# A change to a kernel

A Trainium2 kernel in Tile. Each change is traced through the code before it is run; then its result is given, and at the end why.

## The inputs

From the reference program:

~~~python
kernel_name = 'mk_sandwich_d1_jaxref_r4_2d3a0d'
~~~

The reference program's inputs, by name, type and shape:

~~~text
L0_attn_x: float32 [4, 1024, 512]
L0_attn_Wq: float32 [512, 512]
L0_attn_Wv: float32 [512, 512]
L0_attn_Wo: float32 [512, 512]
L0_attn_Wg: float32 [512, 512]
L0_attn_ln_gamma: float32 [512]
L0_attn_ln_beta: float32 [512]
L0_attn_beta: float32 [16]
L0_ffn_gate_w: float32 [512, 1536]
L0_ffn_up_w: float32 [512, 1536]
L0_ffn_down_w: float32 [1536, 512]
L0_ffn_gate_scale: float32 [1536]
L0_ffn_up_scale: float32 [1536]
L0_ffn_down_scale: float32 [512]
~~~

## The kernel

This version passes the check below. Parts that the changes do not touch are left out, as marked.

~~~python
import math
from contextlib import ExitStack
import concourse.bass as bass
import concourse.tile as tile
from concourse import mybir
from concourse.bass import ds, ts
from concourse.masks import make_identity
from concourse._compat import with_exitstack
F32 = mybir.dt.float32
I32 = mybir.dt.int32
F32R = mybir.dt.float32r
F8 = mybir.dt.float8e4
# ... lines 13 to 38 left out
):
    nc = tc.nc
    NT, D = x.shape
    I = gate_w.shape[1]
    NC = D // P
    NI = I // P
    TB = 512
    NS = TB // P
# ... lines 47 to 49 left out
    const = ctx.enter_context(tc.tile_pool(name="const", bufs=1))
    wpool = ctx.enter_context(tc.tile_pool(name="weights", bufs=1))
    xpool = ctx.enter_context(tc.tile_pool(name="x", bufs=2 * NS))
# ... lines 53 to 55 left out
    dram = ctx.enter_context(tc.tile_pool(name="dram", bufs=2 * NS, space=bass.MemoryType.DRAM))
# ... lines 57 to 68 left out
    def load_x(t, s, queues):
        xt = xpool.tile([P, D], F32, tag="x", name=f"x_{t}_{s}")
        w = D // len(queues)
        for h, queue in enumerate(queues):
            queue.dma_start(xt[:, ts(h, w)], x[ds(t * TB + s * P, P), ts(h, w)])
        return xt
    x_first = [load_x(0, s, [sp, act]) for s in range(NS)]
    def load_const(src, cols, name, queue=None):
        t = const.tile([P, cols], F32, tag=name, name=name)
        (queue or sp).dma_start(t, src)
        return t
    def load_square(src, name):
        w = wpool.tile([P, NC, D], F32, tag=name, name=name)
        v = src.rearrange("(c p) f -> p c f", p=P)
        for h in range(2):
            sp.dma_start(w[:, 2 * h : 2 * h + 2, :], v[:, 2 * h : 2 * h + 2, :])
        return w
    beta_sb = load_const(beta, NC, "beta_sb", act)
    wv_sb = load_square(wvT, "wv_sb")
    wq_sb = load_square(wqT, "wq_sb")
    gate_sb = wpool.tile([P, NC, I], F32R, tag="gate_sb", name="gate_sb")
    up_sb = wpool.tile([P, NC, I], F32R, tag="up_sb", name="up_sb")
    down_sb = wpool.tile([P, NI, D], F32R, tag="down_sb", name="down_sb")
    gate_v = gate_w.rearrange("(c p) f -> p c f", p=P)
    up_v = up_w.rearrange("(c p) f -> p c f", p=P)
    down_v = down_w.rearrange("(c p) f -> p c f", p=P)
    PW = 2 * NC * P
    pieces = []
    for h in range(NI // 2):
# ... lines 98 to 107 stand in the diff
    mean_r = const.tile([P, P], F32R, tag="mean_r", name="mean_r")
    mean_w = mean_r.bitcast(F32)
    dve.memset(mean_w, 1.0 / D)
    eps_sb = const.tile([P, 1], F32, tag="eps_sb", name="eps_sb")
    dve.memset(eps_sb, EPS)
    nhalf = const.tile([P, NS], F32, tag="nhalf", name="nhalf")
    dve.memset(nhalf, -0.5)
    carry = const.tile([P, NC], F32, tag="carry", name="carry")
    over = const.tile([P, len(pieces)], F32, tag="over", name="over")
    total = const.tile([P, 1], F32, tag="total", name="total")
    lam = const.tile([P, NC], F32, tag="lam", name="lam")
    act.activation(lam[:, 0:1], eps_sb, AF.Exp)
    def decay():
        act.activation(lam, beta_sb, AF.Exp, scale=-math.log(2.0))
        dve.tensor_scalar(lam, lam, -1.0, 1.0, ALU.mult, ALU.add)
        dve.tensor_scalar(lam, lam, TINY, 1.0, ALU.max, ALU.min)
    def scratch(n):
        t = big.tile([P, 4, PW], F32, tag=f"x1n{n}", name=f"scr_{n}")
        return [t[:, j, :] for j in range(4)]
    s0, s1 = scratch(0), scratch(1)
    eighths = [s1[3].bitcast(F8)[:, ts(k, PW)] for k in range(2)]
    parts = s0 + s1[:3]
    places = [n if n < 4 else 4 + (n - 4) % 3 for n in range(len(pieces))]
    freed_by = [
        max((m for m in range(n) if places[n] == places[m]), default=None)
        for n in range(len(pieces))
# ... lines 134 to 142 stand in the diff
        for m in range(n + 1, len(pieces)):
            if freed_by[m] == n:
                load_piece(m)
    def round_weights():
        for n in range(len(pieces)):
# ... lines 148 to 154 stand in the diff
                eighth = eighths[n % 2]
# ... lines 156 to 162 stand in the diff
    def rounds(n):
        for _ in range(n):
            next(rounding, None)
    def pass_over():
        dve.reduce_sum(total, over, mybir.AxisListType.X)
        dve.tensor_scalar(total, total, 0.0, None, ALU.mult)
        bits = total.bitcast(I32)
        dve.tensor_scalar(bits, bits, 0x7F800000, None, ALU.bitwise_and)
        column = dram.tile([P, 1], I32, tag="beyond", name="beyond", bufs=1)
        sp.dma_start(column, bits)
        yield
        row = work.tile([P, TB], I32, tag="ret", name="row")[0:1, :P]
        sp.dma_start(row, column.rearrange("p o -> o p"))
        yield
        dve.tensor_reduce(bits[0:1], row, mybir.AxisListType.X, ALU.max)
        sp.dma_start(flag, bits[0:1])
        yield
    passing = pass_over() if flag is not None else iter(())
    def stats(src, mv):
        st = small.tile([P, 6], F32, tag="st", name="st")
        dve.bn_stats(st, src)
        dve.bn_aggr(mv, st)
    def rstd_in_place(var, n):
        pool.tensor_scalar(var, var, EPS, 1.0, ALU.add, ALU.mult)
        pool.tensor_tensor(var, var, nhalf[:, :n], ALU.pow)
    def moments(src):
        mv = small.tile([P, 2], F32, tag="mv", name="mv")
        stats(src, mv)
        rstd_in_place(mv[:, 1:2], 1)
        return mv
    def center_scale(dst, src, mv):
        dve.tensor_scalar(dst, src, mv[:, 0:1], mv[:, 1:2], ALU.subtract, ALU.mult)
# ... lines 195 to 207 left out
    def in_order(bank):
        return bank.rearrange("p (u k) -> p k u", k=2)
    def project(po, w, col, parts, tokens=slice(None)):
        out = po.rearrange("p (g j) -> p g j", j=Q) if len(parts[0].shape) == 4 else po
        for c in range(NC):
            for h, part in enumerate(parts):
# ... lines 214 to 216 left out
                pe.matmul(
                    to, w[:, c, ts(col, P)], row,
                    start=(c == 0 and h == 0), stop=(c == NC - 1 and h == len(parts) - 1),
                )
    homes = {"pa0": ps_a, "pa1": ps_a, "pf": ps_f, "pd0": ps_d, "pd1": ps_d, "pd2": ps_d, "pd3": ps_d}
    pa_turn = [1]
    def ps_tile(name, home="pa"):
# ... lines 224 to 226 left out
        elif home[:2] == "pa":
            pa_turn[0] = int(home[2])
        return homes[home].tile([P, TB], F32, tag=home, name=name)
    def turn(src, name, home="pa"):
        pt = ps_tile(name, home).rearrange("p (c j) -> p c j", c=NC)
        for c in range(NC):
            pe.transpose(pt[:, c, :], src[:, ts(c, P)], ident)
        return pt
    def turn_by_blocks(dst, src, tag, name):
# ... lines 236 to 238 left out
        for b in range(NQ):
            sp.dma_start(
                m[:, b].rearrange("(a i) c j -> i a (c j)", a=NQ),
                t[ts(b, Q)].rearrange("i a c j -> i a (c j)"),
# ... lines 243 to 254 left out
    class Splitter:
# ... lines 256 to 264 left out
        def new_slots(self):
# ... lines 266 to 268 left out
            pairs.append(down_sb[:, NI - 2 : NI, :])
# ... lines 270 to 272 left out
        def copy(self, n):
            k, c = units[n]
            parts = operands.setdefault((k, c), {})
            parts["top"] = dram.tile([P, D], F32, tag=f"top_{k}{c}", name=f"dtop_{k}{c}", bufs=1)
            if k == "o":
                sp.dma_start(parts["top"], woT[ts(c, P), :])
            else:
                src = self.inputs[k].rearrange("(c p) f -> p c f", p=P)[:, :, ts(c, P)]
                sp.dma_start(self.by_chunk(parts["top"]), src)
        def load(self, k):
            w = wpool.tile([P, NC, D], F32R, tag=f"w{k}_sb", name=f"w{k}_units")
            for c in range(NC):
                sp.dma_start(w.bitcast(F32)[:, :, ts(c, P)], self.by_chunk(operands[k, c]["top"]))
            self.raw[k] = w
        def split(self, n):
            k, c = units[n]
            if k == "o":
                w, top = wo_parts["top"].bitcast(F32)[:, c], self.room[n % 2]
                low, diff = wo_parts["low"][:, c], top
            else:
                w, top = self.raw[k].bitcast(F32)[:, :, ts(c, P)], self.by_chunk(self.room[n % 2])
                low, diff = self.slot_of[k, c] = self.slots[len(self.slot_of) % len(self.slots)]
            dve.tensor_scalar(top.bitcast(I32), w.bitcast(I32), TOP_MASK, None, ALU.bitwise_and)
            dve.tensor_tensor(low, w, top, ALU.subtract)
            dve.scalar_tensor_tensor(diff, top, -LOW, low.bitcast(F32), ALU.mult, ALU.add)
            act.activation(low, low.bitcast(F32), AF.Copy, scale=1.0 / LOW)
            self.at_work[n] = {"diff": diff} if k == "o" else {"diff": diff, "low": low}
        def store(self, n):
            k, c = units[n]
            for part, ap in self.at_work.pop(n).items():
                t = dram.tile([P, D], F32, tag=f"{part}_{k}{c}", name=f"d{part}_{k}{c}", bufs=1)
                operands.setdefault((k, c), {})[part] = t
                sp.dma_start(t if k == "o" else self.by_chunk(t), ap if k == "o" else ap.bitcast(F32))
        def part(self, k, c, part):
            if part == "top":
                return self.raw[k][:, :, ts(c, P)]
            return self.slot_of[k, c][("low", "diff").index(part)]
        def keep(self, n):
            k, c = units[n]
            if c == 0:
                room = big.tile([P, 2, NC, D], F32R, tag="x1n0", name="wo_parts")
                wo_parts["top"], wo_parts["low"] = room[:, 0], room[:, 1]
# ... lines 315 to 324 stand in the diff
            for what in self.times.get(when, "").split():
                if what == "r":
                    self.new_room()
                else:
                    do[what[0]](int(what[1:]))
    RING = 4
    fetched, taken, done = [0], [0], [-RING]
    rings = []
    def fetch_weights(count=1):
        done[0] += count
        while fetched[0] < min(done[0] + RING, len(stream)):
            n = fetched[0]
            k, c, part = stream[n]
            if n == 0:
                rings.append(wpool.tile([P, RING, D], F32R, tag="wv_sb", name="w_ring"))
            sp.dma_start(rings[0].bitcast(F32)[:, n % RING], operands[k, c][part])
            fetched[0] += 1
    def next_unit(*what):
        n = taken[0]
        assert stream[n] == what, (stream[n], what)
        taken[0] += 1
        return rings[0][:, n % RING]
    gaps = {
        -2: [("begin", "v", 0)], -1: [("end", "v", 0), ("begin", "v", 1)],
        0: [("end", "v", 1)], 1: [("begin", "v", 2)], 2: [("end", "v", 2), ("begin", "v", 3)],
        3: [("end", "v", 3)], 4: [("begin", "q", 0)], 5: [("end", "q", 0), ("begin", "q", 1)],
        6: [("end", "q", 1)], 7: [("begin", "q", 2)], 8: [("end", "q", 2), ("begin", "q", 3)],
        9: [("end", "q", 3)], 10: [("begin", "g", 0)], 12: [("end", "g", 0)],
        13: [("begin", "g", 1)], 14: [("end", "g", 1)], 15: [("begin", "g", 2)],
        16: [("end", "g", 2)], 17: [("begin", "g", 3)], 18: [("end", "g", 3)],
# ... lines 355 to 359 left out
    class Retention:
# ... lines 361 to 364 left out
        def __init__(self, t, xt=None):
            self.t = t
            self.xt = xt or [load_x(t, s, [sp]) for s in range(NS)]
            self.mv = small.tile([P, NS, 2], F32, tag="mv4", name=f"mv4_{t}", bufs=2)
# ... lines 369 to 376 left out
        def stats(self, s):
            stats(self.xt[s], self.mv[:, s, :])
        def rstd(self, s=None):
            if s is None:
                rstd_in_place(self.mv[:, :, 1], NS)
            else:
                rstd_in_place(self.mv[:, s, 1:2], 1)
        def load_again(self):
            self.xt = [load_x(self.t, s, [sp]) for s in range(NS)]
        def new_xnT(self):
            if self.passes and not self.fast:
                home = down_sb[:, NI // 2 : NI // 2 + NC, :]
                self.xnT = home.rearrange("p a (g c j) -> p (a g) c j", c=NC, j=Q)
                self.low, self.diff = (w[:, :, I // 2 : I // 2 + TB] for w in (gate_sb, up_sb))
            else:
                kind = F32R if self.fast else F32
                self.xnT = big.tile([P, TB // Q, NC, Q], kind, tag="xnT", name=f"xnT_{self.t}")
            self.by_chunk = self.xnT.rearrange("p g c j -> p c g j")
        def shift(self):
            mean, rstd = self.mv[:, :, 0], self.mv[:, :, 1]
            pool.tensor_scalar(mean, mean, -1.0, 1.0, ALU.mult, ALU.mult)
            pool.tensor_tensor(mean, mean, rstd, ALU.mult)
        def norm_x(self, s, shifted=False):
            if self.fast:
                mean, rstd = self.mv[:, s, 0:1], self.mv[:, s, 1:2]
                act.activation(self.xt[s], self.xt[s], AF.Identity, bias=mean, scale=rstd)
                self.x1n[s] = self.xt[s]
                return
            xn = work.tile([P, D], F32, tag="tok", name=f"xn_{self.t}_{s}", bufs=4)
            if shifted:
                mean, rstd = self.mv[:, s, 0:1], self.mv[:, s, 1:2]
                act.activation(xn, self.xt[s], AF.Identity, bias=mean, scale=rstd)
            else:
                center_scale(xn, self.xt[s], self.mv[:, s, :])
            self.x1n[s] = xn
        def turn_x(self, s, home="pa"):
            self.ptx[s] = turn(self.x1n.pop(s), f"ptx_{self.t}_{s}", home)
        def keep_x(self, s, copy=act.copy):
            copy(self.by_chunk[:, :, ts(s, NQ)], self.ptx.pop(s).rearrange("p c (b j) -> p c b j", j=Q))
        def cut_x(self, s):
            x = self.ptx.pop(s)
            self.top[s] = top = work.tile([P, NC, P], F32, tag="tok", name=f"top_{self.t}_{s}", bufs=4)
            dve.tensor_scalar(top.bitcast(I32), x.bitcast(I32), TOP_MASK, None, ALU.bitwise_and)
            act.copy(self.by_chunk[:, :, ts(s, NQ)], top.rearrange("p c (b j) -> p c b j", j=Q))
            dve.tensor_tensor(self.low[:, :, ts(s, P)], x, top, ALU.subtract)
        def part_x(self, s):
            low = self.low[:, :, ts(s, P)].bitcast(F32)
            dve.scalar_tensor_tensor(
                self.diff[:, :, ts(s, P)], low, -1.0 / LOW, self.top.pop(s), ALU.mult, ALU.add
            )
        def flip_x(self, s):
            if s == 0:
                self.m = dram.tile([TB, D], F32, tag="turn_x", name=f"mx_{self.t}", bufs=2)
# ... lines 430 to 438 left out
        def store_x(self, s):
            sp.dma_start(self.m[ts(s, P), :], self.flipped.pop(s))
        def send_x(self, s):
            self.flip_x(s)
            self.store_x(s)
        def fetch_x(self, s=None):
            xnT = self.xnT.bitcast(F32)
            tokens, groups = (slice(None), slice(None)) if s is None else (ts(s, 2 * P), ts(s, 2 * P // Q))
            for a in range(NQ):
                sp.dma_start(
                    xnT[ts(a, Q), groups].rearrange("p g c j -> p g (c j)"),
                    self.m[tokens, ts(a, P)].rearrange("(g i) f -> i g f", i=Q),
                )
        def quarter(self, part, k):
            n = TB // Q // NS
            if part is self.xnT:
                return self.by_chunk[:, :, ts(k, n)]
            return part[:, :, ts(k, P)].rearrange("p c (g j) -> p c g j", j=Q)
        def low_of(self, k):
            if k == 0:
                self.low = wpool.tile([P, NC, TB], F32R, tag="wo_sb" if self.t > FAST else "wq_sb", name=f"low_{self.t}")
            if self.t == FAST and k < 2:
                if k == 0:
                    self.tops = work.tile([P, 2, D], F32, tag="xn", name=f"tops_{self.t}", bufs=1)
                top = self.tops[:, k, :]
            elif self.t > FAST and k == NS - 1:
                top = work.tile([P, 2, D], F32, tag="xn", name=f"top_{self.t}_{k}", bufs=1)[:, 0, :]
            elif k == NS - 2:
                top = work.tile([P, D], F32, tag="rstd", name=f"top_{self.t}_{k}", bufs=1)
            else:
                top = work.tile([P, D], F32, tag="ret", name=f"top_{self.t}_{k}")
            self.top[k] = top = top.rearrange("p (c g j) -> p c g j", c=NC, j=Q)
            x = self.quarter(self.xnT, k)
            dve.tensor_scalar(top.bitcast(I32), x.bitcast(I32), TOP_MASK, None, ALU.bitwise_and)
            dve.tensor_tensor(self.quarter(self.low, k), x.bitcast(F32), top, ALU.subtract)
        def diff_of(self, k):
# ... lines 475 to 477 left out
            dve.scalar_tensor_tensor(
                self.quarter(self.diff, k), low, -1.0 / LOW, self.top.pop(k), ALU.mult, ALU.add
            )
        def pass_of(self, bank, k, c, part):
            if self.fast:
                w = next_unit(k, c, part).rearrange("p (c f) -> p c f", c=NC)
            else:
                w = splitter.part(k, c, part)
# ... lines 486 to 495 left out
        def begin(self, k, c, home):
# ... lines 497 to 499 left out
            act.activation(bank, bank, AF.Copy, scale=1.0 + LOW)
        def end(self, k, c):
            bank = self.bank.pop((k, c))
            self.pass_of(bank, k, c, "diff")
            bank = in_order(bank)
            if k == "v":
# ... lines 506 to 508 left out
                for h in range(2):
                    y = self.y[:, c, ts(h, H)]
                    dve.tensor_tensor_scan(
                        y, lam[:, c : c + 1].to_broadcast([P, H]), bank[:, h], start,
                        ALU.mult, ALU.add,
# ... lines 514 to 516 left out
            elif k == "q":
                y = self.y
                yc = y[:, c, :].rearrange("p (h f) -> p h f", h=2)
                dve.tensor_tensor(yc, bank, yc, ALU.mult)
                if c == 0:
                    self.sum = work.tile([P, TB], F32, tag="rstd", name=f"ysum_{self.t}", bufs=1)
                elif c == 1:
# ... lines 524 to 528 left out
        def gap(self, n):
            for what, k, c in gaps.get(n, ()):
                if what == "end":
                    self.end(k, c)
                else:
                    self.begin(k, c, f"pa{c % 2}")
        def mid(self, c):
# ... lines 536 to 543 left out
        def cut_y(self, *chunks):
            for c in chunks:
# ... lines 546 to 549 left out
                act.copy(self.y_top[c], top)
        def rest_of_y(self):
            self.y_diff = big.tile([P, NC, TB], F32R, tag="y", name=f"y_diff_{self.t}")
            for c in range(NC):
                dve.scalar_tensor_tensor(
                    self.y_diff[:, c, :], self.y_low[:, c, :].bitcast(F32), -1.0 / LOW,
                    self.y_top[c].bitcast(F32), ALU.mult, ALU.add,
# ... lines 557 to 560 left out
        def o_pass(self, part, s):
# ... lines 562 to 568 left out
            for c in range(NC):
# ... lines 570 to 575 left out
                pe.matmul(
                    as_read(self.po[s]), y[c][:, ts(s, P)], in_turn(w),
                    start=part == "top" and c == 0, stop=True, skip_group_check=True,
                )
                if part == "diff" and s == NS - 1:
                    fetch_weights()
            if part == "low":
                act.activation(self.po[s], self.po[s], AF.Copy, scale=1.0 + LOW)
# ... lines 584 to 587 left out
        def scan(self, c):
            self.ret[c] = ret = work.tile([P, TB], F32, tag="ret", name=f"ret_{self.t}_{c}")
            first = (self.t * TB) % seq == 0
            dve.tensor_tensor_scan(
# ... lines 592 to 595 left out
                ALU.mult,
# ... lines 597 to 603 left out
        def y_of(self, c):
            if c == 0:
                self.y = big.tile([P, NC, TB], F32, tag="y", name=f"y_{self.t}")
                self.sum = work.tile([P, TB], F32, tag="rstd", name=f"ysum_{self.t}", bufs=1)
            y = self.y
            dve.tensor_tensor(y[:, c, :], self.pq.pop(c), self.ret.pop(c), ALU.mult)
            if c == 1:
                pool.tensor_tensor(self.sum, y[:, 0, :], y[:, 1, :], ALU.add)
            elif c > 1:
                pool.tensor_tensor(self.sum, self.sum, y[:, c, :], ALU.add)
        def halves(self):
            self.hi, self.lo = (
                work.tile([P, TB], F32R, tag="ret", name=f"half_{self.t}") for _ in range(2)
            )
            act.copy(self.hi, self.sum)
            dve.tensor_tensor(self.lo, self.sum, self.hi, ALU.subtract)
# ... lines 620 to 625 left out
        def mean(self):
            self.mu = ps_tile(f"mu_{self.t}", "pa1" if self.fast else "pa")
            self.average(self.mu)
        def center_y(self):
            y = self.y
            self.sum = work.tile([P, TB], F32, tag="rstd", name=f"sqsum_{self.t}", bufs=1)
            for c in range(NC):
                dve.tensor_tensor(y[:, c, :], y[:, c, :], self.mu, ALU.subtract)
                if c == 0:
                    act.activation(self.sum, y[:, 0, :], AF.Square)
                else:
                    sq = work.tile([P, TB], F32, tag="ret", name=f"sq_{self.t}_{c}")
                    act.activation(sq, y[:, c, :], AF.Square)
                    pool.tensor_tensor(self.sum, self.sum, sq, ALU.add)
# ... lines 640 to 648 left out
        def rstd_y(self):
            dve.reciprocal(self.column, self.column)
            self.sum = work.tile([P, TB], F32, tag="rstd", name=f"rstd_{self.t}", bufs=1)
# ... lines 652 to 655 left out
        def gate(self, c, home="pa"):
            self.pg[c] = ps_tile(f"pg_{self.t}_{c}", home)
            project(self.pg[c], wg_sb, c, [self.by_chunk])
        def silu(self, c):
            home = big if c == 3 else work
            tag, bufs = ("fuse", 3) if home is big else ("sg", 3)
            self.g[c] = home.tile([P, TB], F32, tag=tag, name=f"g_{self.t}_{c}", bufs=bufs)
            act.activation(self.g[c], self.pg.pop(c), AF.Silu)
        def g_of(self, c, home="pa"):
            self.gate(c, home)
            self.silu(c)
        def scale_y(self, c):
            y = self.y
            dve.scalar_tensor_tensor(
                y[:, c, :], y[:, c, :], gamma_sb[:, c : c + 1], self.sum, ALU.mult, ALU.mult
            )
        def gate_y(self, c):
            y = self.y[:, c, :]
            if self.passes:
                g = self.mid(c)
            else:
                g = self.g.pop(c)
            dve.scalar_tensor_tensor(y, y, lnb_sb[:, c : c + 1], g, ALU.add, ALU.mult)
# ... lines 679 to 681 left out
        def o(self, s, home="pa"):
            self.po[s] = ps_tile(f"po_{self.t}_{s}", home)
            for c in range(NC):
                pe.matmul(
                    self.po[s], self.y[:, c, ts(s, P)], wo_sb[:, c, :],
# ... lines 687 to 690 left out
        def x1_of(self, s):
# ... lines 692 to 694 left out
            if self.fast:
                to, po = to.rearrange("p (k u) -> p k u", k=2), in_order(po)
# ... lines 697 to 714 left out
        def part(self, h, s):
            part = self.x1nT[:, h, :, ts(s, P)]
# ... lines 717 to 719 left out
        def upper_of(self, s):
            act.copy(self.part(0, s), self.pt[s])
# ... lines 722 to 724 left out
    class Ffn:
        def __init__(self, a):
# ... lines 727 to 731 left out
            self.x1, self.d = [], [None] * NS
# ... lines 733 to 736 left out
        def gate(self, i):
            pg = ps_f.tile([P, TB], F32, tag="pf", name=f"pfg_{self.t}_{i}")
            project(pg, gate_sb, i, self.parts)
            self.g[i] = work.tile([P, TB], F32, tag="sg", name=f"gate_{self.t}_{i}", bufs=3)
            act.activation(self.g[i], pg, AF.Silu, scale=gs_sb[:, i : i + 1])
        def up(self, i):
            self.pu = ps_f.tile([P, TB], F32, tag="pf", name=f"pfu_{self.t}_{i}")
            project(self.pu, up_sb, i, self.parts)
        def fuse(self, i):
            g = self.g[i]
            dve.scalar_tensor_tensor(g, self.pu, us_sb[:, i : i + 1], g, ALU.mult, ALU.mult)
            k = i % 7
            if self.last and k > 2:
                f = self.more[(k - 3) // 2][:, (k - 3) % 2, :, :]
            else:
                f = big.tile([P, 2, TB], F32R, tag="fuse", name=f"fuse_{self.t}_{i}", bufs=3)
            act.copy(f[:, 0, :], g)
            self.f[i] = f
        def rest(self, i):
            f = self.f[i]
            dve.tensor_tensor(f[:, 1, :], self.g.pop(i), f[:, 0, :], ALU.subtract)
        def sums(self):
            self.pds = [ps_tile(f"pd_{self.t}_{s}", f"pd{s}") for s in range(NS)]
        def down(self, i, tokens=None):
            f = self.f[i]
            for s in range(NS) if tokens is None else tokens:
                for h in range(2):
                    pe.matmul(
                        as_read(self.pds[s]), in_order(f[:, h, :])[:, s // 2, ts(s % 2, P)],
                        down_sb[:, i, :].rearrange("p (k u) -> p u k", k=2),
                        start=(i == 0 and h == 0), stop=(i == NI - 1 and h == 1),
                    )
        def fetch(self, first=0, last=NS):
            for s in range(first, last):
                x1 = xpool.tile([P, D], F32, tag="x", name=f"x1_{self.t}_{s}")
                sp.dma_start(x1, self.kept[s])
                self.x1.append(x1)
        def scale(self, s):
# ... lines 775 to 781 stand in the diff
            if s is None:
                rstd_in_place(self.mv[:, :, 1], NS)
            else:
                rstd_in_place(self.mv[:, s, 1:2], 1)
        def shift(self):
            mean, rstd = self.mv[:, :, 0], self.mv[:, :, 1]
            pool.tensor_scalar(mean, mean, -1.0, 1.0, ALU.mult, ALU.mult)
            pool.tensor_tensor(mean, mean, rstd, ALU.mult)
        def norm_shifted(self, s):
            mean, rstd = self.mv[:, s, 0:1], self.mv[:, s, 1:2]
            act.activation(self.d[s], self.d[s], AF.Identity, bias=mean, scale=rstd)
        def root(self, s):
            var = self.mv[:, s, 1:2]
            act.activation(var, var, AF.Sqrt, bias=eps_sb)
        def inverse(self, s):
            var = self.mv[:, s, 1:2]
            dve.reciprocal(var, var)
        def norm(self, s, center=center_scale):
            center(self.d[s], self.d[s], self.mv[:, s, :])
        def add(self, s, engine=pool):
            if engine is dve and s == NS - 1:
                return self.add_halves(s)
            engine.tensor_tensor(self.d[s], self.d[s], self.x1[s], ALU.add)
            self.store(s)
        def add_halves(self, s):
            for h, queue in enumerate((sp, act)):
                cols = ts(h, D // 2)
                dve.tensor_tensor(self.d[s][:, cols], self.d[s][:, cols], self.x1[s][:, cols], ALU.add)
                queue.dma_start(out[ds(self.t * TB + s * P, P), cols], self.d[s][:, cols])
        def store(self, s):
            sp.dma_start(out[ds(self.t * TB + s * P, P), :], self.d[s])
# ... lines 813 to 815 left out
    idle = ps_d.tile([P, P], F32, tag="pd0", name="idle")
    splitter = Splitter()
    for n in range(8, 12):
        splitter.copy(n)
    b = Retention(1)
    splitter.load("g")
    wg_sb = splitter.raw["g"].bitcast(F32)
# ... lines 823 to 826 left out
    ds_sb = load_const(down_s.to_broadcast([P, D]), D, "ds_sb")
    splitter.new_room()
    splitter.new_slots()
    a = Retention(0, x_first)
    a.new_xnT()
    warm(14)
    early, later = slice(0, TB // Q // 2), slice(TB // Q // 2, TB // Q)
    a.stats(0)
    a.rstd(0)
    for s in range(NS):
        if s + 1 < NS:
            a.stats(s + 1)
            a.rstd(s + 1)
        a.norm_x(s)
        a.turn_x(s)
        a.keep_x(s)
        if s == 0:
            warm(4)
        if s == 1:
            warm(2)
            a.v(0, "pf", early)
        if s == 3:
            a.v(1, "pf", early)
    decay()
    for n in range(4):
        splitter.copy(n)
    for n in range(2):
        load_piece(n)
    wo_sb = load_square(woT, "wo_sb")
    a.v(0, "pf", later)
# ... lines 857 to 867 stand in the diff
    splitter.store(8)
    a.q(2)
# ... lines 870 to 876 stand in the diff
    for n in range(2, 4):
        load_piece(n)
# ... lines 879 to 926 stand in the diff
    rounds(3)
# ... lines 928 to 936 stand in the diff
    a.o_moments(1)
# ... lines 938 to 952 stand in the diff
    a.upper_of(0)
    a.o_moments(3)
    a.x1_moments(2)
    a.x1_of(3)
    a.x1n_of(2)
    a.rest_of(0)
    b.begin("v", 1, "pf")
    a.turn_x1n(1)
    a.upper_of(1)
    b.end("v", 0)
    splitter.split(5)
    splitter.store(4)
    b.begin("v", 2, "pd0")
    a.rest_of(1)
    b.end("v", 1)
    a.turn_x1n(2)
    a.upper_of(2)
    b.begin("v", 3, "pd1")
    a.x1_moments(3)
    a.x1n_of(3)
    a.rest_of(2)
    b.end("v", 2)
    splitter.split(6)
# ... lines 976 to 982 stand in the diff
    b.end("q", 0)
# ... lines 984 to 998 stand in the diff
        fast = b is not None and b.fast
        for i in range(NI):
            if t > 0 and (t > 1 or i) and not (fast and i == 11):
                (f if i else l).rest((i - 1) % NI)
            if t == 0 and i == 0:
                n = Retention(2)
            if t > 0 and b and i == 0 and t < NB - 2:
                n = Retention(t + 2)
            if l and not n and i == 0:
                l.fetch()
            if n and t and i == 1:
                n.stats(2)
                n.stats(3)
                n.rstd()
                n.shift()
            if l and i == 2:
                for s in range(NS if b else NS // 2):
                    l.scale(s)
            if l and not b and i == 3:
                for s in range(NS // 2, NS):
                    l.scale(s)
            if l and not b and i in (6, 7):
                for s in range(2 * i - 12, 2 * i - 10):
                    l.norm(s)
                    l.add(s)
            if fast and i == 3:
                l.stats(3)
                l.rstd()
                l.shift()
            if t == 0 and i == 4:
                b.z(0)
# ... lines 1030 to 1043 stand in the diff
                n.store_x(2)
                n.store_x(3)
            if n and t and i == 7:
                n.fetch_x(1)
            if fast and i == 8:
                b.o_moments(0)
                b.o_moments(1)
                b.x1_of(0)
                b.x1_of(1)
            if n and t and i == 8:
                n.low_of(0)
                n.low_of(1)
            if fast and i == 2:
                l.stats(0)
            if fast and i == 6:
# ... lines 1059 to 1071 stand in the diff
                b.z(1)
            if t == 0 and i == 5:
                b.z(2)
# ... lines 1075 to 1081 stand in the diff
            if t == 0 and 7 <= i < 9:
                b.move_x1n(i - 7)()
            if t == 0 and 8 <= i < 10:
                b.upper_of(i - 8)
            if t == 0 and 6 <= i < 9:
                b.o_moments(i - 6)
            if fast and i == 9:
                b.x1_moments(0)
                b.x1_moments(1)
                b.x1n_of(0, shift_scale)
                b.x1n_of(1, shift_scale)
                if n:
                    n.diff_of(0)
                    n.diff_of(1)
            if fast and i == 10:
                b.x1_of(2)
                b.x1_of(3)
            f.up(i)
            if n and i == 11:
                n.gap(-2)
# ... lines 1102 to 1107 stand in the diff
                b.o_moments(3)
            if b and i == (11 if t else 10):
                b.x1n_of(3, center_scale)
            if fast and i == 11:
                f.rest(10)
            if t == 0 and i == 10:
                b.upper_of(2)
            if fast and i == 9:
                b.o_moments(2)
                loads = [b.move_x1n(s) for s in range(2)]
            if fast and i == 11:
                for s in range(2):
                    b.upper_of(s)
                    b.rest_of(s)
            if t == 0 and i == 3:
                b.rstd_y()
            if fast and i == 4:
                b.halves()
            if fast and i < 6:
                b.gap(3 * i + 1)
            if n and t and i == 1:
                for s in range(NS):
                    n.norm_x(s)
                n.flip_x(0)
                n.flip_x(1)
            if fast and i == 2:
                l.stats(1)
            if fast and i == 3:
                b.halves()
                l.norm_shifted(0)
                l.norm_shifted(1)
                l.add(0)
                l.add(1)
            if fast and i == 5:
                for c in range(NC):
                    b.scale_y(c)
            if fast and i == 5:
                for s in (2, 3):
                    l.norm_shifted(s)
                    l.add(s)
            if fast and i == 6:
                b.split_y(*range(NC))
            if fast and i == 7:
                b.rest_of_y()
            splitter.at(t, i, "mid")
            if t == NB - 1 and 1 < i < 5:
                next(passing, None)
            if n and t and i == 2:
                l.fetch(0, 2)
            if fast and 7 <= i < 10:
                b.o_gap(3 * i - 20)
            if fast and i == 9:
                for load in loads:
                    load()
                b.o_moments(3)
# ... lines 1163 to 1171 stand in the diff
            if fast and i == 10:
                b.x1_moments(2)
                b.x1_moments(3)
                b.x1n_of(2)
                if n:
# ... lines 1177 to 1202 stand in the diff
            if t == 0 and 8 <= i < 11:
                b.rest_of(i - 8)
            if n and t > 0 and i in (6, 7):
                if i == 6:
# ... lines 1207 to 1215 stand in the diff
            if t == 0 and i == 8:
                fetch_weights(RING)
            if i == f.lag:
                f.sums()
            if f.lag <= i < (NI if b else NI - 1):
                f.down(i - f.lag)
            elif l and i < 2 and (b or i == 0):
                l.down(NI - 2 + i if b else NI - 1)
            if b and not n and i == 11:
                b.turn_x1n(2)
                b.upper_of(2)
                b.rest_of(2)
                b.turn_x1n(3)
                b.upper_of(3)
                b.rest_of(3)
                f.down(NI - 2)
            if n and i == 11:
                if t:
                    b.turn_x1n(2, "pf")
                    b.upper_of(2)
                    b.rest_of(2)
                b.turn_x1n(3, "pf")
                b.upper_of(3)
                b.rest_of(3)
            if fast and i < 3:
# ... lines 1241 to 1243 left out
            if fast and i == 2:
                l.stats(2)
            if fast and i == 3:
                b.mean()
                b.center_y()
# ... lines 1249 to 1261 left out
            splitter.at(t, i, "end")
            if n and t and i == 0:
                n.stats(0)
                n.stats(1)
# ... lines 1266 to 1283 left out
    for s in range(2, NS):
        for i in steps:
            l.down(i, [s])
    for s in range(NS):
        l.scale(s)
        l.stats(s)
# ... lines 1290 to 1293 left out
        l.norm(s, shift_scale if s < NS - 1 else center_scale)
    l.add(NS - 1, dve)
@with_exitstack
def round_exactly(ctx: ExitStack, tc: tile.TileContext, kept, weights, names):
    nc = tc.nc
    const = ctx.enter_context(tc.tile_pool(name="units", bufs=1))
# ... lines 1300 to 1304 left out
    with tc.tile_pool(name="pieces", bufs=3) as pool:
        for src, name in zip(weights, names):
            dst = kept.tile(list(src.shape), F32, tag=name, name=name)
            for r in range(src.shape[0] // P):
                w = pool.tile([P, src.shape[1]], F32, tag="w", name=f"{name}_w_{r}")
                c = pool.tile([P, src.shape[1]], F32, tag="c", name=f"{name}_c_{r}")
                nc.sync.dma_start(w, src[ts(r, P), :])
# ... lines 1312 to 1316 left out
                nc.vector.tensor_tensor(c, w, w, ALU.mult)
                nc.vector.tensor_scalar(c, c, 448.0**2, 3e38, ALU.is_gt, ALU.mult)
                nc.vector.tensor_scalar(c, c, 3e38, None, ALU.mult)
                nc.vector.tensor_scalar(c, c, 0.0, None, ALU.mult)
                nc.vector.tensor_tensor(w, w, c, ALU.add)
                nc.sync.dma_start(dst[ts(r, P), :], w)
# ... lines 1323 to 1336 left out
def kernel(**inputs):
# ... lines 1338 to 1345 left out
    B, L, D = x.shape
# ... lines 1347 to 1374 left out
~~~

## The check

Each version is built for the chip and then run in the instruction-level simulator with its race detector on. The run must end, and the outputs must be finite and agree with the reference within bounds. A version can fail by a data race, a semaphore race, a deadlock, NaN or inf, wrong values, a read of memory that it has not written, or a refusal by the build. The simulator fills memory that was never written with NaN and refuses most reads of bytes that still belong to an earlier tile. Tile gives a tile its slot at its first write; tiles of one tag take their slots in the order in which the code first writes them, while other ready work may be reordered; a deadlock over slots is found when the kernel is built. The race detector takes semaphore waits and drains, with what follows from them, as order. Queue order serves between TensorE's matmuls and transposes, except in the row-tile case below; on another engine it does not order a compute instruction's write after an earlier compute instruction's read, whatever the distance. It also counts as data races, when nothing orders them, two engines on one PSUM bank and 32-partition quadrant, reads included; two matmuls from different row tiles of one tiling mode into one bank and quadrant; and two Pool instructions in which different Q7 cores both read or both write the same 16 partitions, the cores being counted from each operand's start partition. A wait on an engine's compute instruction covers its earlier compute instructions. Most reads of SBUF or PSUM bytes last written under another tensor's name are refused, padding included.

## Change 1, to the kernel above

~~~diff
--- before.py
+++ after.py
@@ -98,10 +98,7 @@
         pieces += [
             (gate_sb[:, :, ts(h, 2 * P)], gate_v[:, :, ts(h, 2 * P)]),
             (up_sb[:, :, ts(h, 2 * P)], up_v[:, :, ts(h, 2 * P)]),
-            (
-                down_sb[:, ts(h, 2), :].rearrange("p a (k u) -> p a u k", k=2),
-                down_v[:, ts(h, 2), :],
-            ),
+            (down_sb[:, ts(h, 2), :], down_v[:, ts(h, 2), :]),
         ]
     ident = const.tile([P, P], F32, tag="ident", name="ident")
     make_identity(nc, ident)
@@ -134,9 +131,6 @@
     ]
     def as_dst(z, n):
         return z.rearrange("p (a b) -> p a b", a=2 if n % 3 == 2 else NC)
-    def like(z, n):
-        z = as_dst(z, n)
-        return z.rearrange("p a (u k) -> p a u k", k=2) if n % 3 == 2 else z
     def load_piece(n):
         sp.dma_start(as_dst(parts[places[n]], n), pieces[n][1])
     def load_next(n):
@@ -148,7 +142,7 @@
             w = parts[places[n]]
             if flag is None:
                 yield
-                act.copy(pieces[n][0], like(w, n))
+                act.copy(pieces[n][0], as_dst(w, n))
                 load_next(n)
                 yield
             else:
@@ -156,7 +150,7 @@
                 dve.tensor_copy(eighth, w, saturate=False)
                 load_next(n)
                 yield
-                act.activation(pieces[n][0], like(eighth, n), AF.Copy, accum_out=over[:, n : n + 1])
+                act.activation(pieces[n][0], as_dst(eighth, n), AF.Copy, accum_out=over[:, n : n + 1])
                 yield
             yield
     rounding = round_weights()
@@ -315,10 +309,9 @@
             sp.dma_start(wo_parts["top"].bitcast(F32)[:, c], operands[k, c]["top"])
         times = {
             (0, 1, "end"): "c12", (0, 2, "end"): "c13", (0, 3, "end"): "c14", (0, 4, "end"): "c15",
-            (1, 0, "mid"): "r w12 w13",
-            (1, 0, "end"): "w14 w15", (1, 1, "end"): "s12", (1, 2, "start"): "s13",
-            (1, 2, "end"): "k12 s14", (1, 3, "start"): "k13", (1, 3, "end"): "s15 k14",
-            (1, 4, "mid"): "k15",
+            (1, 0, "start"): "r w12 w13 w14 w15", (1, 0, "mid"): "s12", (1, 0, "end"): "s13",
+            (1, 1, "start"): "k12", (1, 1, "mid"): "k13", (1, 3, "start"): "s14",
+            (1, 3, "end"): "s15", (1, 4, "start"): "k14", (1, 4, "end"): "k15",
         }
         def at(self, *when):
             do = {"c": self.copy, "s": self.split, "k": self.store, "w": self.keep}
@@ -775,7 +768,11 @@
             if s == 0:
                 self.mv = small.tile([P, NS, 2], F32, tag="mv4", name=f"mvd_{self.t}", bufs=2)
             self.d[s] = work.tile([P, D], F32, tag="tok", name=f"d_{self.t}_{s}", bufs=4)
-            dve.tensor_tensor(self.d[s], self.pds[s], ds_sb, ALU.mult)
+            halves = "p (k u) -> p k u"
+            dve.tensor_tensor(
+                self.d[s].rearrange(halves, k=2), in_order(self.pds[s]), ds_sb.rearrange(halves, k=2),
+                ALU.mult,
+            )
         def stats(self, s):
             stats(self.d[s], self.mv[:, s, :])
         def rstd(self, s=None):
@@ -857,11 +854,19 @@
     a.scan(0)
     a.v(1, "pf", later)
     a.scan(1)
+    b.stats(0)
     a.q(0)
     a.y_of(0)
+    b.stats(1)
+    b.stats(2)
     a.q(1)
     a.y_of(1)
+    b.stats(3)
+    b.rstd()
+    b.shift()
     splitter.split(8)
+    for s in range(NS):
+        b.norm_x(s, True)
     a.v(2, "pf")
     a.scan(2)
     splitter.split(9)
@@ -870,7 +875,9 @@
     a.y_of(2)
     splitter.split(10)
     splitter.store(9)
-    b.stats(0)
+    b.new_xnT()
+    b.turn_x(0, "pd0")
+    b.turn_x(1, "pd1")
     a.v(3, "pf")
     a.scan(3)
     splitter.load("v")
@@ -879,48 +886,38 @@
     for n in range(4, 8):
         splitter.copy(n)
     splitter.store(10)
-    for s in range(1, NS):
-        b.stats(s)
+    b.turn_x(2, "pd2")
+    b.turn_x(3, "pd3")
+    b.cut_x(0)
     a.q(3)
     splitter.load("q")
     for n in range(4, 7):
         load_piece(n)
     a.y_of(3)
-    b.rstd()
-    b.shift()
     splitter.split(11)
-    rounds(2)
+    b.cut_x(1)
     a.g_of(0, "pf")
-    for s in range(NS):
-        b.norm_x(s, True)
     a.mean()
     a.center_y()
     splitter.store(11)
-    b.new_xnT()
     a.g_of(1, "pf")
-    b.turn_x(0, "pd0")
-    b.turn_x(1, "pd1")
-    b.cut_x(0)
-    b.cut_x(1)
-    a.gate(2, "pf")
-    b.turn_x(2, "pd2")
-    b.turn_x(3, "pd3")
     b.cut_x(2)
     b.cut_x(3)
+    rounds(3)
+    a.g_of(2, "pf")
     splitter.split(0)
-    rounds(3)
-    a.silu(2)
     a.gate(3, "pf")
-    a.silu(3)
-    splitter.store(0)
     a.var()
     for s in range(NS):
         b.part_x(s)
     a.rstd_y()
+    a.silu(3)
+    splitter.store(0)
     for c, home in enumerate(("pa0", "pf", "pf", "pa1")):
         b.begin("g", c, home)
     for c in range(NC):
         a.z(c)
+    rounds(3)
     for c in range(NC):
         b.end("g", c)
     splitter.split(1)
@@ -928,9 +925,9 @@
     a.o(0, "pd0")
     splitter.split(2)
     splitter.store(1)
-    rounds(3)
     a.o_moments(0)
     a.x1_of(0)
+    rounds(2)
     a.o(1, "pd1")
     splitter.split(3)
     splitter.store(2)
@@ -938,15 +935,16 @@
     a.x1_moments(0)
     a.x1_of(1)
     a.x1n_of(0)
+    rounds(1)
     a.o(2, "pd2")
-    rounds(1)
+    rounds(3)
+    splitter.split(4)
     a.o_moments(2)
     a.x1_moments(1)
     a.x1_of(2)
     a.x1n_of(1)
     splitter.store(3)
     a.o(3, "pd3")
-    splitter.split(4)
     a.new_x1nT()
     b.begin("v", 0, "pf")
     a.turn_x1n(0)
@@ -976,7 +974,6 @@
     splitter.store(5)
     b.begin("q", 0, "pd2")
     b.end("v", 3)
-    rounds(3)
     b.begin("q", 1, "pd3")
     a.turn_x1n(3)
     a.upper_of(3)
@@ -984,15 +981,15 @@
     splitter.split(7)
     splitter.store(6)
     a.rest_of(3)
-    rounds(3)
     b.begin("q", 2, "pf")
     b.end("q", 1)
+    rounds(3)
     b.begin("q", 3, "pf")
-    rounds(3)
     b.end("q", 2)
     rounds(3)
     b.end("q", 3)
     splitter.store(7)
+    rounds(3)
     l = None
     for t in range(NB):
         f, n = Ffn(a), None
@@ -1030,14 +1027,14 @@
             if t == 0 and 7 <= i < 11:
                 b.x1_moments(i - 7)
             f.gate(i)
-            if t == 0 and i in (4, 5):
-                n.norm_x(2 * i - 8, True)
-                n.norm_x(2 * i - 7, True)
+            if t == 0 and i in (5, 6):
+                n.norm_x(2 * i - 10, True)
+                n.norm_x(2 * i - 9, True)
             if fast and i < 7:
                 b.gap(3 * i)
             if fast and 7 <= i < 10:
                 b.o_gap(3 * i - 21)
-            if t == 0 and i == 6:
+            if t == 0 and i == 7:
                 n.fetch_x()
             splitter.at(t, i, "start")
             if n and t and i == 2:
@@ -1059,13 +1056,7 @@
                 b.gate_y(3)
                 b.cut_y(3)
             if t == 0 and i == 1:
-                b.mean()
-                b.center_y()
-            if t == 0 and i == 2:
-                n.stats(2)
-                n.stats(3)
-                n.rstd()
-                n.shift()
+                b.halves()
             if t == 0 and i == 3:
                 b.var()
             if t == 0 and i == 4:
@@ -1075,7 +1066,7 @@
                 b.z(3)
             if t == 0 and 6 <= i < 10:
                 b.o(i - 6)
-            if t == 0 and i == 7:
+            if t == 0 and i == 8:
                 b.new_x1nT()
             if t == 0 and 7 <= i < 10:
                 b.x1n_of(i - 7)
@@ -1102,6 +1093,11 @@
             if fast and i == 11:
                 b.new_x1nT()
             f.fuse(i)
+            if t == 0 and i == 1:
+                b.mean()
+                b.center_y()
+            if t == 0 and i == 2:
+                b.halves()
             if t == 0 and i == 9:
                 load = b.move_x1n(2)
                 load()
@@ -1163,9 +1159,9 @@
             if n and t and i == 8:
                 n.low_of(2)
                 n.low_of(3)
-            if t == 0 and i in (7, 8):
-                n.low_of(2 * i - 14)
-                n.low_of(2 * i - 13)
+            if t == 0 and i in (8, 9):
+                n.low_of(2 * i - 16)
+                n.low_of(2 * i - 15)
             if t == 0 and i == 10:
                 n.diff_of(0)
                 n.diff_of(1)
@@ -1177,26 +1173,20 @@
                     n.diff_of(2)
                     n.diff_of(3)
             if t == 0:
-                if i == 0:
-                    rounds(3)
-                    b.halves()
-                    rounds(3)
-                elif i == 2:
-                    rounds(5)
-                    b.halves()
-                    rounds(1)
-                elif i < 6:
-                    rounds(6)
+                rounds(3 if i < 6 else 6 if i < 8 else 0)
                 if i < 11:
                     f.rest(i)
-                if i < 2:
+                if i < 4:
                     n.stats(i)
+                if i == 3:
+                    n.rstd()
+                    n.shift()
             if l and not b and i in (4, 5):
                 l.stats(2 * i - 8)
                 l.stats(2 * i - 7)
                 if i == 5:
                     l.rstd()
-            if n and i == (6 if t else 5):
+            if n and i == 6:
                 n.new_xnT()
             if t == 0 and 6 <= i < 10:
                 b.x1_of(i - 6)
@@ -1207,9 +1197,9 @@
                     n.fetch_x(0)
             if fast and i == 6:
                 b.load_again()
-            if t == 0 and i in (4, 5):
-                n.send_x(2 * i - 8)
-                n.send_x(2 * i - 7)
+            if t == 0 and i in (5, 6):
+                n.send_x(2 * i - 10)
+                n.send_x(2 * i - 9)
             if t == 0 and i == 10:
                 n.diff_of(2)
                 n.diff_of(3)
~~~

### Trace

1. The diff, in order.
- Piece list: the down entry loses its `(k u) -> u k` destination view. `like` goes and `as_dst` serves both rounding branches.
- `times`: room, keeps and stores of units 12–15 and splits of units 12–14 move (tag `x1n0`, room halves `n % 2`).
- `Ffn.scale`: reads `pds` through `in_order`, with `d` and `ds_sb` viewed `(k u)`.
- Prologue: b's stats, rstd, shift, norm, turns (pd0–pd3, tag `tok`) and cuts move earlier. `rounds`, `silu`, `split(4)` and `store(0)` move.
- Loop at t = 0: n's stats, norm, send, fetch and `low_of` move; b's `halves`, `mean`, `center_y` and `new_x1nT` move; `rounds` per trip changes.

2. Layout of down. Before, location k*256+u of a `down_sb` row held source column 2u+k. The matmul reads `"p (k u) -> p u k"`, so moving element 2u+k was source column 2u+k. Now location k*256+u holds column k*256+u, so moving element 2u+k is column k*256+u. The old code read `self.pds[s]` linearly and was right, so the output view `as_read` keeps the linear order. `in_order` is `"p (u k) -> p k u"`: output (k,u) takes bank element 2u+k, which is column k*256+u, into `d[k*256+u]`, times `ds_sb[k*256+u]`. First (0,0): column 0. Middle (1,0): bank element 1, column 256. Last (1,255): bank element 511, column 511. The tail's `l.down(i, [s])` and `l.scale(s)` share these methods. Both layouts agree.

3. Operand shapes. A down piece is [P,2,512] and `as_dst` gives a=2 over 1024 elements; gate and up are [P,4,256]. `scale` has three [P,2,256] operands, one from PSUM, as the Trainium skill's PSUM page permits for VectorE. The output goes to SBUF. Nothing is refused here.

4. Does every piece get rounded in time? Each piece takes three `next` calls, and its ACT write falls on call 3n+2. There are 18 pieces (NI = 12), so 54 calls. New prologue: 3+3+3+2+1+3+3+3+3 = 24; the old sum was also 24. Loop: 3 on each of trips 0–5 gives 42, and 6 on trips 6 and 7 gives 54. Trip 2 needs pieces 3, 4 (call 14) and has 30. Trip 6 needs 9, 10 (call 32) and has 42. Trip 8 needs 12, 13 (call 41) and has 54. Trip 10 needs 15, 16 (call 50). Down pieces trail in the same way; the last, 17, is written on call 53, in trip 7. Every reader follows its writer.

5. Does rounding hit b's borrowed areas? b's `xnT` is `down_sb` rows 6–9, and `low` and `diff` are columns 768–1279: pieces 9–14. Piece 9 is written on call 29, inside the loop, after `b.end("q", 3)`. The last slot pair named, `down_sb[:, NI - 2 : NI, :]`, is piece 17. The other pairs are in lines left out. Piece 4 (`up_sb` columns 256–511, call 14) now comes before `b.begin("v", 0, "pf")` instead of after `b.end("v", 3)`. No printed line places a slot there, so this stays an unproved risk.

6. Does `a.new_x1nT` meet live scratch? Pieces 0–3 sit in s0 once, and piece 3 is read by call 11 at the latest. Counts before `a.new_x1nT` are 3, 6, 9, 11, 12, 15. s0 is free. Later pieces turn through s1, whose last use is trip 7; `b.new_x1nT` moves to trip 8 accordingly.

7. Does `b.move_x1n(0)()` at trip 7 need the tile made at trip 8? In the fast path the loads run at i = 9 and `new_x1nT` at i = 11, so the move does not use `x1nT`. `upper_of(0)` is at trip 8, after `new_x1nT` in the same trip, and `rest_of` follows. The question closes.

8. The `tok` tag, four slots. `b.norm_x` fills four with `xn_1_*`. The turns into pd0–pd3 all precede the first `cut_x`, so `top_1_0` waits only on transposes already issued. The pd banks are cleared by the cuts before `a.o(0, "pd0")`. `idle` in pd0 was last used by `warm` in the printed code. No cycle appears.

9. b's early chain: four stats, then `rstd`, `shift`, `norm_x(s, True)`, `new_xnT`, turns, cuts, `part_x`. The values are written before being read, and b's x loads were issued by `Retention(1)`. `a.gate(3, "pf")` is read by `silu(3)` before `begin("g", 1, "pf")`. `splitter.split(0)` still precedes `begin("g")`, and `split(4)` still lies between `end("g")` and `begin("v", 0)`, so live slot counts do not grow.

10. n at t = 0: stats 0–3 at trips 0–3, rstd and shift at 3, `norm_x` pairs 0,1 at 5 and 2,3 at 6, `send_x` the same. `new_xnT` is at 6 and `fetch_x` at 7. `low_of` takes 0,1 at 8 and 2,3 at 9, and `diff_of` comes at 10. The `rstd` tile for k = 2 follows b's own use, which ends by trip 6. Every index runs 0–3 once.

11. b's mean: `halves` at trip 1 before `mean` and `center_y`; `halves` at trip 2 before `var` at 3 and `rstd_y` at 3. The single `rstd` slot passes from ysum, read by `halves`, to sqsum. In order.

12. Units 12–15: s12, s13, k12, k13, s14, s15, k14, k15. Room half 0 is stored by k12 before s14 writes it; half 1 by k13 before s15. Copies c12–c15 all come at t = 0. `keep(12)` takes `x1n0` at (1,0,"start"), after `f.up(11)` of t = 0, the last reader of a's tile there. `k15` at trip 4 precedes `o_gap` at trip 7. The room is held from (1,0,"mid") rather than (1,1,"end"); its tag is in lines left out. The `xn` users printed lie at t = 0 trips 8–10 and from t = 1 trip 8 on, which do not overlap.

13. Weighing. Every printed order closes. The riskiest new access is the reread of `pds`, closed by `in_order` against the `(k u)` view of `d`. What remains is piece 4's earlier rounding beside slots whose places are unseen, and the longer hold on the room. The forecast is a pass.

Verdict before the run: it passes the check (chance of passing: 75 in 100).

### Result

The version passed the check. It also gave the right result on a Trainium2 chip.

## Why change 1 passed

A near version read memory that it had not written, or went out of bounds:

~~~text
RuntimeError: Attempt to read data for sbuf tensor over_122 (id: 21) accessed memory that's partially uninitialized
~~~

From that version to this one:

~~~diff
--- before.py
+++ after.py
@@ -938,4 +938,5 @@
     rounds(1)
     a.o(2, "pd2")
+    rounds(3)
     splitter.split(4)
     a.o_moments(2)
~~~

The easiest thing to break was the total number of `next(rounding, None)` calls. The generator yields three times per piece, so piece n's `act.activation(..., accum_out=over[:, n : n + 1])` runs on call 3n+2. The last of the 18 pieces, 17, needs call 53.

The passing version makes 24 calls in the prologue and 30 in the loop, 54 in all: 3 on each of trips 0 to 5, then 6 on trips 6 and 7 by `rounds(3 if i < 6 else 6 if i < 8 else 0)`.

The near version differs only by the missing `rounds(3)` after `a.o(2, "pd2")`. That gives 21 + 30 = 51 calls, which ends piece 16 and never starts piece 17. Column 17 of `over` stays unwritten. `dve.reduce_sum(total, over, mybir.AxisListType.X)` in `pass_over` reads all 18 columns, and the message names `over` as partially uninitialized.

Rows 10 and 11 of `down_sb` would lack their weights too. They were likely not refused because `pairs.append(down_sb[:, NI - 2 : NI, :])` lends them to the splitter, whose writes would fill them. The deciding rule, no read of unwritten bytes, comes from the check and the message.

The trace in hindsight. The forecast was right. Step 4 decided it: 24, 42 and 54 calls, with piece 17 on call 53, all recount correctly. It did not name `over`, the buffer whose read the near version trips on, and step 13 put the greatest risk at `pds` instead. Step 5's open doubt about piece 4 beside unseen slots and step 12's about the longer hold on the room are settled for this run by the pass. Those two steps, and step 10's "ends by trip 6", rested partly on left-out lines.

To carry over. When a change redistributes calls that advance a generator emitting writes, total the calls against the number the last write needs, and check every reader of the whole buffer, side outputs such as an accumulator column included.
